# A change to a kernel

A Trainium2 kernel in raw Bass. Each change is traced through the code before it is run; then its result is given, and at the end why.

## The inputs

From the reference program:

~~~python
kernel_name = 'mk_seq_preln_d1_jaxref_r4_237fb2'
~~~

The reference program's inputs, by name, type and shape:

~~~text
L0_attn_x: float32 [4, 1024, 256]
L0_attn_wq: float32 [256, 1024]
L0_attn_wk_down: float32 [256, 64]
L0_attn_wv_down: float32 [256, 64]
L0_attn_wk_up: float32 [32, 128]
L0_attn_wv_up: float32 [32, 128]
L0_attn_wo: float32 [1024, 256]
L0_ffn_attn_mask: bool [1024, 1024]
L0_ffn_Wg: float32 [256, 16]
L0_ffn_Wq: float32 [16, 256, 64]
L0_ffn_bq: float32 [16, 64]
L0_ffn_Wkv: float32 [16, 256, 128]
L0_ffn_bkv: float32 [16, 128]
L0_ffn_Wo: float32 [16, 64, 256]
L0_ffn_bo: float32 [256]
L0_ffn_ln_g: float32 [256]
L0_ffn_ln_b: float32 [256]
~~~

## The kernel

This version passes the check below. Parts that the changes do not touch are left out, as marked.

~~~python
from contextlib import ExitStack
import concourse.bass as bass
from concourse import mybir
B, T, D = 4, 1024, 256
NH, NKV, DH, DL = 8, 2, 128, 32
HG = NH // NKV
P = 128
TT = T // P
CH = 512
NC = T // CH
CT = CH // P
ND = D // P
KS = 3 * DL
KM = KS + 2
EPS = 1e-5
# ... lines 16 to 31 left out
def mx_units():
    out = []
    for t in range(TT):
        w = (t % CT + 1) * P
        per = HG if HG * w <= 2 * CH else 2
        out += [(t, h, per, 1, w) for h in range(0, HG, per)]
        if t >= CT:
            out += [(t, h, 2, 0, CH) for h in range(0, HG, 2)]
    return out
MX = mx_units()
NMX = len(MX)
MX_C0 = sum(u[0] < CT for u in MX)
# ... lines 44 to 54 stand in the diff
    return [[u for u in uses if u not in names] for uses in window]
USES_AT = {
    FIRST: [without(WINDOW0, "sum1", "sT1", "rT1", "f2", "f3"), WINDOW1],
    MID: [WINDOW0, WINDOW1],
    LAST: [without(WINDOW0, "xT0", "xT1", "xT2", "xT3", "k0", "k1", "qa0", "qa1", "v"),
# ... lines 60 to 65 stand in the diff
    ACT, ALU, AX = mybir.ActivationFunctionType, mybir.AluOpType, mybir.AxisListType
    with ExitStack() as ctx:
        def sb(name, shape, dtype=F):
            return ctx.enter_context(nc.sbuf_tensor(name, shape, dtype))
        def ps(name, shape, dtype=F):
            return ctx.enter_context(nc.psum_tensor(name, shape, dtype))
        def sem(name):
            return ctx.enter_context(nc.semaphore(name))
        ident = sb("ident", [P, P])
# ... lines 75 to 81 stand in the diff
        wkd = sb("wkd", [P, ND, NKV * DL])
        wvd = sb("wvd", [P, ND, NKV * DL])
        wvo = sb("wvo", [P, NKV, D])
        upT = sb("upT", [P, 2, DL])
        up = sb("up", [DL, 2, DH])
        x = sb("x", [P, B, TT, D])
        xn = sb("xn", [P, TT, D])
        xnT = sb("xnT", [P, ND, T])
        q_hi = sb("q_hi", [P, T], R)
        q_lo = sb("q_lo", [P, T], R)
        k_hi = sb("k_hi", [NKV * DL, T], R)
        k_lo = sb("k_lo", [NKV * DL, T], R)
        v_both = sb("v_both", [P, TT, NKV * DL])
        qs = [sb(f"qs{g}", [KM, NC, HG, CH], R) for g in range(NKV)]
        ks = [sb(f"ks{g}", [KM, T], R) for g in range(NKV)]
        v = [sb(f"v{g}", [P, TT, DL]) for g in range(NKV)]
        pr = sb("pr", [P, 8, HG, CH])
        u_raw = sb("u_raw", [P, CH])
        s_raw = sb("s_raw", [P, CH])
        r_q = sb("r_q", [P, CT, HG])
        r_wide = sb("r_wide", [P, CT, HG, DL])
        uT = [sb(f"uT{g}", [P, T]) for g in range(NKV)]
        mx_part = sb("mx_part", [P, NC, 2, HG, CT])
# ... lines 105 to 133 stand in the diff
        mx_free = sem("mx_free")
        mx_step = sem("mx_step")
        max_ready = sem("max_ready")
        rows_in = sem("rows_in")
        st_full = sem("st_full")
        exp_done = sem("exp_done")
        diag_done = sem("diag_done")
        pair_done = sem("pair_done")
        pv_done = sem("pv_done")
        u_read = sem("u_read")
        wide_ready = sem("wide_ready")
        u_ready = sem("u_ready")
# ... lines 146 to 151 stand in the diff
        xn_ready = sem("xn_ready")
        x1_ready = sem("x1_ready")
        x1b_ready = sem("x1b_ready")
        y_ready = sem("y_ready")
        out_done = sem("out_done")
        carrier = sem("carrier")
        def flat(table):
            return [name for e in range(NE) for name in table[e]]
        def wait_apart(eng, *waits):
            for s, v in waits:
                eng.wait_ge(s, v)
                eng.sem_inc(carrier, 1)
        PV_AHEAD, PAIRS_AHEAD, U_AHEAD, Y_AHEAD = 3, 2, 1, 1
        def pv_count(w, tiles):
            return w * NE + (PV_AHEAD + tiles)
        def pair_count(w, pairs):
            return w * (NE // 2) + (PAIRS_AHEAD + pairs)
        def u_count(w, chunks):
            return w * NC + (U_AHEAD + chunks)
        def y_count(b, chunks):
            return b * NC + (Y_AHEAD + chunks)
        def uses_of(kind):
# ... lines 174 to 181 stand in the diff
        USES_ALL = uses_before(B - 1) + uses_of(LAST)
        def sum0_before(b, g, kind):
            if g:
                return use_no(b, 0, kind, "sum0")
            names = flat(USES_AT[MID][1])
            return uses_before(b) - (len(names) - names.index("sum0"))
# ... lines 188 to 204 stand in the diff
                    sp.dma_start(qs[g][piece * DL:(piece + 1) * DL, c, :, :].bitcast(F), src[:, s].bitcast(F)
                                 ).then_inc(qstack_in[g][c], 16)
            def stack_k(g, c):
                s = slice(c * CH, (c + 1) * CH)
# ... lines 209 to 229 stand in the diff
                if kind != FIRST:
                    put(b - 1, 1)
                wait_apart(sp, (st_full, w * NST + ST_END[7]),
                           (sh_read, use_no(b, 0, kind, "k0") + 1))
                stack_k(0, 0)
                wait_apart(sp, (sh_read, use_no(b, 0, kind, "qa0") + 1))
                stack_q(0, 0)
                wait_apart(sp, (st_full, w * NST + NST),
                           (sh_read, use_no(b, 0, kind, "k1") + 1))
                stack_k(0, 1)
                wait_apart(sp, (sh_read, use_no(b, 0, kind, "qa1") + 1))
                stack_q(0, 1)
                wait_apart(sp, (st_full, w * NST + (NST + ST_END[3])),
                           (sh_read, use_no(b, 1, kind, "qb0") + 1))
                stack_q(1, 0)
                wait_apart(sp, (st_full, w * NST + (NST + ST_END[7])))
                stack_k(1, 0)
                put(b, 0)
                wait_apart(sp, (st_full, w * NST + 2 * NST))
                stack_k(1, 1)
                wait_apart(sp, (sh_read, use_no(b, 1, kind, "qb1") + 1))
                stack_q(1, 1)
            def put(b, c):
                wait_apart(sp, (y_ready, y_count(b, c + 1)))
                sp.dma_start(out_d.rearrange("b (c t p) d -> b c p t d", c=NC, p=P)[b, c], y[:, :, :]
                             ).then_inc(out_done, 16)
            batch(0, FIRST)
            with sp.Fori(1, B - 1) as b:
                batch(b, MID)
            put(B - 2, 1)
            put(B - 1, 0)
            put(B - 1, 1)
            sp.wait_ge(out_done, 16 * y_count(B, 0))
# ... lines 263 to 270 stand in the diff
                off = first_query(c, kt)
                width = CH - off
                if n == 0 or ST[n - 1][0] != e:
                    if kt == 0:
                        pe.wait_ge(rows_in, w * 64 + 32 * (c + 1))
                if not (isinstance(w, int) and w == 0 and n < 2):
                    pe.wait_ge(exp_done, w * NST + (n - 1))
                nc.tensor.matmul(st_ps[n % 2][:, 0:nh * width], ks[g][0:KM, kt * P:(kt + 1) * P],
                                 qs[g][0:KM, c, h0:h0 + nh, off:CH], start=True, stop=True).then_inc(st_full, 1)
            def mx(w, bb, g, n):
                t, h0, nh, own, width = MX[n]
                if n == 0:
                    pe.wait_ge(qstack_in[g][0], (bb + 1) * 16 * 3)
                    pe.wait_ge(kstack_in[g][0], (bb + 1) * 16 * 3)
                if n == MX_C0:
                    pe.wait_ge(qstack_in[g][1], (bb + 1) * 16 * 3)
                    pe.wait_ge(kstack_in[g][1], (bb + 1) * 16 * 3)
# ... lines 288 to 290 left out
                k0 = (t // CT) * CH if own else 0
                bank = mx_ps[n % 2]
                for i in range(nh):
                    last = nc.tensor.matmul(bank[:, i * pitch:i * pitch + width],
                                            qs[g][0:KS, t // CT, h0 + i, t % CT * P:(t % CT + 1) * P],
                                            ks[g][0:KS, k0:k0 + width], start=True, stop=not own)
                    if own:
                        last = nc.tensor.matmul(bank[:, i * pitch + width - P:i * pitch + width],
                                                identb[:, :], maskb[:, :], start=False, stop=True)
                last.then_inc(mx_full, 1)
            def pv(w, g, e):
# ... lines 302 to 306 left out
                if kt == 0 and not (isinstance(w, int) and w == 0 and c == 0):
                    pe.wait_ge(u_read, u_count(w, c))
                if kt >= CT * c:
                    pe.wait_ge(diag_done, w * TT + (kt + 1))
                else:
                    pe.wait_ge(exp_done, w * NST + ST_END[e])
                for h in range(HG):
                    last = nc.tensor.matmul(u_ps[h * DL:(h + 1) * DL, off:CH], v[g][:, kt, :],
                                            pr[:, slot, h, off:CH], start=kt == 0, stop=kt == CT * (c + 1) - 1)
# ... lines 316 to 321 stand in the diff
                    for h in range(HG):
                        last = nc.tensor.matmul(sh_ps[h * DL:(h + 1) * DL, off:CH], ones[:, :],
# ... lines 324 to 369 stand in the diff
                        pe.wait_ge(u_ready, u_count(w, 1))
                    if c == 2:
                        pe.wait_ge(u_ready, u_count(w - 1, 2))
# ... lines 373 to 413 stand in the diff
                mx(0, 0, 0, i)
            def batch(b, kind):
                for g in range(NKV):
                    w = b * 2 + g
                    wn = b * 2 + (g + 1)
                    no_m = kind == LAST and g == 1
# ... lines 420 to 444 left out
            for i, name in enumerate(USES_END):
                fill(name, USES_ALL + i, 2 * B, 0, 0)
        @block.scalar
        def _(act):
            def exps(w, e, sum_before, between=None):
                c, kt = TILES[e]
                off = first_query(c, kt)
                width = CH - off
                slot = e // 2 if e % 2 == 0 else 6 + (e // 2) % 2
# ... lines 454 to 460 stand in the diff
                n0 = ST_END[e - 1] if e else 0
                for n in range(n0, ST_END[e]):
# ... lines 463 to 466 left out
                    nc.scalar.activation(pr[:, slot, h0:h0 + nh, off:CH],
                                         st_ps[n % 2][:, 0:nh * width].rearrange("p (h q) -> p h q", h=nh),
                                         ACT.Exp, scale=SCALE).then_inc(exp_done, 1)
            def copy_u(w, c):
                act.wait_ge(pv_done, pv_count(w, CT if c == 0 else NE))
                if not (isinstance(w, int) and w == 0 and c == 0):
# ... lines 473 to 534 stand in the diff
                    w = b * 2 + g
                    no_before = kind == FIRST and g == 0
                    sums = [None if no_before else sum0_before(b, g, kind),
                            None if no_before else use_no(b, g, kind, "sum1")]
# ... lines 539 to 551 left out
                        exps(b * 2 + 1, 0, use_no(b, 0, kind, "sum0"))
                    elif kind != LAST:
                        exps(b * 2 + 2, 0, use_no(b, 1, kind, "sum0"))
# ... lines 555 to 561 left out
        def _(dve):
            def maxima(w, n):
                t, h0, nh, own, width = MX[n]
                pitch = 2 * CH // nh if width * nh > CH else width
                dve.wait_ge(mx_full, w * NMX + (n + 1))
                nc.vector.tensor_reduce(mx_part[:, t // CT, own, h0:h0 + nh, t % CT],
                                        mx_ps[n % 2][:, 0:nh * pitch].rearrange("p (h k) -> p h k", h=nh)[:, :, 0:width],
# ... lines 569 to 575 stand in the diff
                                            ).then_inc(mx_step, 1)
                    dve.wait_ge(mx_step, w * 3 + 2)
                    m = mx_all[:, :, :]
                nc.vector.tensor_scalar(mx_split[:, 0, :, :], m, -1.0, None, ALU.mult).then_inc(mx_step, 1)
                dve.wait_ge(mx_step, w * 3 + (3 if c else 1))
# ... lines 581 to 619 stand in the diff
                wait_apart(dve, (sh_read, n + 1))
                for t in range(2 * j, 2 * j + 2):
                    last = nc.vector.bn_stats(st2[:, t % CT, :], x[:, b, t, :])
                if j % 2:
                    last.then_inc(ln_step, 1)
            def norm2_stats(steps):
                wait_apart(dve, (ln_step, steps + 1))
                for t in range(CT):
                    last = nc.vector.bn_aggr(mv2[:, t, :], st2[:, t, :])
                last.then_inc(ln_step, 1)
                dve.wait_ge(ln_step, steps + 2)
                nc.vector.tensor_scalar(var2[:, :], mv2[:, :, 1], 1.0 + EPS, EPS * EPS, ALU.mult, ALU.add
                                        ).then_inc(var_ready, 1)
            def norm2_apply(b, c, powers, steps):
                dve.wait_ge(out_done, y_count(b, c) * 16)
                for t in range(CT):
                    last = nc.vector.scalar_tensor_tensor(out=y[:, t, :], in0=x[:, b, c * CT + t, :], scalar=mv2[:, t, 0:1],
                                                          in1=lng[:, :], op0=ALU.subtract, op1=ALU.mult)
                last.then_inc(ln_step, 1)
                dve.wait_ge(ln_step, steps + 3)
                dve.wait_ge(rstd_ready, powers)
                dve.wait_ge(x1b_ready, b * NC + (c + 1))
                for t in range(CT):
                    last = nc.vector.scalar_tensor_tensor(out=y[:, t, :], in0=y[:, t, :], scalar=rstd2[:, t:t + 1],
                                                          in1=x1b[:, t, :], op0=ALU.mult, op1=ALU.add)
                last.then_inc(y_ready, 1)
            def low(name, n, nb):
# ... lines 647 to 661 stand in the diff
                nc.vector.memset(ks[g][KS:KM, :].bitcast(F), 1.0)
# ... lines 663 to 682 stand in the diff
                if name[0] in "kq":
                    low(name, n, b + 1)
                if name[:2] == "sT":
                    reciprocals(n)
                if name == "rT0":
                    divide(w, g, 0, n)
                if name == "rT1":
                    divide(w - 1, 1 - g, 1, n)
# ... lines 691 to 697 stand in the diff
                    no_m = kind == LAST and g == 1
                    for e in range(NE):
# ... lines 700 to 721 stand in the diff
                            norm2_apply(b - 1 if g == 0 else b, 1 - g, powers + 1, steps)
                            steps, powers = steps + 3, powers + 1
                return steps, powers
            batch(0, FIRST)
            with dve.Fori(1, B - 1) as b:
                batch(b, MID)
            steps, powers = batch(B - 1, LAST)
# ... lines 729 to 735 left out
        def _(pool):
            pool.sem_inc(pair_done, PAIRS_AHEAD)
            pool.sem_inc(y_ready, Y_AHEAD)
            pool.sem_inc(out_done, 16 * Y_AHEAD)
            nc.gpsimd.memset(ident[:, :], 0.0).then_inc(const_step, 1)
# ... lines 741 to 747 left out
            nc.gpsimd.tensor_copy(identb[:, :], ident[:, :]).then_inc(consts_ready, 1)
            def rsqrt(out, in_, n, count):
                pool.wait_ge(var_ready, count)
                nc.gpsimd.tensor_tensor(out, in_, minus_half[:, 0:n], ALU.pow).then_inc(rstd_ready, 1)
            def diagonal(w, e):
# ... lines 753 to 757 left out
                nc.gpsimd.affine_select(out=blk, in_=blk, compare_op=ALU.is_ge, fill=0.0, base=0,
                                        pattern=[[0, HG], [1, P]], channel_multiplier=-1).then_inc(diag_done, 1)
            def pair(w, e):
# ... lines 761 to 763 left out
                if kt >= CT * c:
                    pool.wait_ge(diag_done, w * TT + (kt + 1))
                else:
                    pool.wait_ge(exp_done, w * NST + ST_END[e])
                even = pr[:, e // 2, :, off:CH]
                nc.gpsimd.tensor_tensor(even, even, pr[:, 6 + (e // 2) % 2, :, off:CH], ALU.add).then_inc(pair_done, 1)
            def take_v(g):
                nc.gpsimd.tensor_copy(v[g][:, :, :], v_both[:, :, g * DL:(g + 1) * DL]).then_inc(v_ready, 1)
            def add_bias(b, c, reads):
                pool.wait_ge(sh_read, reads)
                pool.wait_ge(y_ready, y_count(b, c))
# ... lines 775 to 794 stand in the diff
                        if e % 2:
                            pair(w, e)
                        for name in USES_AT[kind][g][e]:
                            if name in ("f1", "f3"):
                                cc = int(name[1]) // 2
                                rsqrt(rstd2[:, :], var2[:, :], CT, powers + 1)
                                powers = powers + 1
                                add_bias(b - cc, cc, use_no(b, g, kind, name) + 1)
# ... lines 803 to 812 left out
            powers = batch(B - 1, LAST)
# ... lines 814 to 833 left out
~~~

## The check

Each version is built for the chip and then run in the instruction-level simulator with its race detector on. The run must end, and the outputs must be finite and agree with the reference within bounds. A version can fail by a data race, a semaphore race, a deadlock, NaN or inf, wrong values, a read of memory that it has not written, or a refusal by the build. The simulator fills memory that was never written with NaN and refuses most reads of bytes that still belong to an earlier tile. The race detector takes semaphore waits and drains, with what follows from them, as order. Queue order serves between TensorE's matmuls and transposes, except in the row-tile case below; on another engine it does not order a compute instruction's write after an earlier compute instruction's read, whatever the distance. It also counts as data races, when nothing orders them, two engines on one PSUM bank and 32-partition quadrant, reads included; two matmuls from different row tiles of one tiling mode into one bank and quadrant; and two Pool instructions in which different Q7 cores both read or both write the same 16 partitions, the cores being counted from each operand's start partition. A wait on an engine's compute instruction covers its earlier compute instructions. Most reads of SBUF or PSUM bytes last written under another tensor's name are refused, padding included.

## Change 1, to the kernel above

~~~diff
--- before.py
+++ after.py
@@ -44,11 +44,12 @@
 MX_AT = [1, 1, 1, 1, 1, 1, 2, 2, 2, 2, 3, 3]
 MX_FROM = [sum(MX_AT[:e]) for e in range(NE)]
 assert sum(MX_AT) == NMX and NMX % 2 == 0 and NST % 2 == 0 and NE == 12
-USES_START = ["wqT0", "wqT1", "wqT2", "wqT3", "upT", "wq", "wo", "xT0", "xT1", "k0", "qa0", "xT2", "xT3",
-              "k1", "qa1", "v", "qb0", "qb1", "m0"]
+USES_START = ["wqT0", "wqT1", "wqT2", "wqT3", "upT", "wq", "xT0", "xT1", "k0", "qa0", "xT2", "xT3",
+              "k1", "qa1", "wo", "v", "qb0", "qb1", "m0"]
+SETUP = USES_START.index("xT0")
 FIRST, MID, LAST = 0, 1, 2
-WINDOW0 = [[], ["m1", "sum1"], ["sT1"], ["rT1", "xT0"], ["f2", "xT1"], ["f3", "m0"], ["sum0", "xT2"],
-           ["sT0", "xT3"], ["rT0", "k0"], ["qa0", "k1"], ["v"], ["qa1"]]
+WINDOW0 = [[], ["m1", "sum1"], ["xT0", "sT1"], ["xT1", "rT1"], ["xT2", "f2"], ["f3", "m0"], ["xT3", "sum0"],
+           ["k0", "sT0"], ["qa0", "rT0"], ["k1"], ["qa1"], ["v"]]
 WINDOW1 = [[], ["m1", "sum1"], ["sT1"], ["rT1", "qb0"], ["qb1"], ["m0"], ["sum0"],
            ["sT0"], ["rT0"], ["f0"], ["f1"], []]
 def without(window, *names):
@@ -60,6 +61,7 @@
            without(WINDOW1, "qb0", "qb1", "m0")],
 }
 USES_END = ["sum1", "sT1", "rT1", "f2", "f3"]
+ADD_AT = {9: 6, 11: 8}
 APPLY_AT = [8, 11]
 def program(nc, x_d, wq_d, wkd_d, wvd_d, wku_d, wvu_d, wo_d, lng_d, lnb_d, out_d):
     F, R, BF = mybir.dt.float32, mybir.dt.float32r, mybir.dt.bfloat16
@@ -75,7 +77,7 @@
         identb = sb("identb", [P, P], BF)
         maskb = sb("maskb", [P, P], BF)
         ones = sb("ones", [P, DL])
-        minus_half = sb("minus_half", [P, TT])
+        minus_half = sb("minus_half", [P, B * TT])
         lng = sb("lng", [P, D])
         lnb = sb("lnb", [P, D])
         wqk = sb("wqk", [P, ND, NH * DL])
@@ -105,29 +107,34 @@
         mx_all = sb("mx_all", [P, HG, CT])
         mx_split = sb("mx_split", [P, 2, HG, CT], R)
         mx_row = sb("mx_row", [2 * HG * CT, P], R)
-        st1 = sb("st1", [P, TT, 6])
-        mv1 = sb("mv1", [P, TT, 2])
-        var1 = sb("var1", [P, TT])
-        rstd1 = sb("rstd1", [P, TT])
+        st1 = sb("st1", [P, B, TT, 6])
+        mv1 = sb("mv1", [P, B, TT, 2])
+        var1 = sb("var1", [P, B, TT])
+        rstd1 = sb("rstd1", [P, B, TT])
         st2 = sb("st2", [P, CT, 6])
         mv2 = sb("mv2", [P, CT, 2])
         var2 = sb("var2", [P, CT])
         rstd2 = sb("rstd2", [P, CT])
         x1b = sb("x1b", [P, CT, D])
         y = sb("y", [P, CT, D])
-        wq_in = pr[:, 0, :, :].rearrange("p a b -> p (a b)").rearrange("p (c n) -> p c n", c=ND)
+        wq_in_sb = pr[:, 0, :, :].rearrange("p a b -> p (a b)").rearrange("p (c n) -> p c n", c=ND)
         wo_in = pr[:, 1, :, :].rearrange("p a b -> p (a b)").rearrange("p (h n) -> p h n", h=NH)
         wqT = pr[:, 2, :, :].rearrange("p a b -> p (a b)").rearrange("p (h n) -> p h n", h=NH)
         mx_ps = [ps(f"mx_ps{i}", [P, 2 * CH]) for i in range(2)]
         st_ps = [ps(f"st_ps{i}", [P, CH]) for i in range(2)]
         u_ps = ps("u_ps", [P, CH])
         sh_ps = ps("sh_ps", [P, CH])
+        start_ps = [sh_ps, st_ps[0], st_ps[1], u_ps]
         weights_in = sem("weights_in")
+        wq_in = sem("wq_in")
+        wo_loaded = sem("wo_loaded")
+        ln_in = sem("ln_in")
         x0_in = sem("x0_in")
         x_in = sem("x_in")
         const_step = sem("const_step")
         consts_ready = sem("consts_ready")
         sh_full = sem("sh_full")
+        start_read = [sem(f"start_read{i}") for i in range(4)]
         sh_read = sem("sh_read")
         hi_ready = sem("hi_ready")
         mx_full = sem("mx_full")
@@ -146,6 +153,7 @@
         v_ready = sem("v_ready")
         qstack_in = [[sem(f"qstack_in{g}{c}") for c in range(NC)] for g in range(NKV)]
         kstack_in = [[sem(f"kstack_in{g}{c}") for c in range(NC)] for g in range(NKV)]
+        quad_done = sem("quad_done")
         ln_step = sem("ln_step")
         var_ready = sem("var_ready")
         rstd_ready = sem("rstd_ready")
@@ -174,8 +182,18 @@
             return sum(len(flat(USES_AT[kind][g])) for g in range(NKV))
         def uses_before(b):
             if isinstance(b, int) and b == 0:
-                return len(USES_START)
-            return (b - 1) * uses_of(MID) + (len(USES_START) + uses_of(FIRST))
+                return 0
+            return (b - 1) * uses_of(MID) + uses_of(FIRST)
+        def start_bank(name):
+            return start_ps[USES_START.index(name) % len(start_ps)]
+        def start_sem(name):
+            return start_read[USES_START.index(name) % len(start_ps)]
+        def start_full(name):
+            return USES_START.index(name) + 1
+        def wait_start(eng, name):
+            eng.wait_ge(start_sem(name), USES_START.index(name) // len(start_ps) + 1)
+        def sh_fills(n):
+            return n + (len(USES_START) + 1)
         def use_no(b, g, kind, name):
             before = len(flat(USES_AT[kind][0])) if g else 0
             return uses_before(b) + (before + flat(USES_AT[kind][g]).index(name))
@@ -188,17 +206,17 @@
         block = ctx.enter_context(nc.Block())
         @block.sync
         def _(sp):
-            sp.dma_start(x[:, 0, :, :], x_d[0].rearrange("(t p) d -> p t d", p=P)).then_inc(x0_in, 16)
-            sp.dma_start(wq_in, wq_d.rearrange("(c p) n -> p c n", p=P)).then_inc(weights_in, 16)
             sp.dma_start(up[:, 0, :], wku_d).then_inc(weights_in, 16)
             sp.dma_start(up[:, 1, :], wvu_d).then_inc(weights_in, 16)
+            sp.dma_start(wq_in_sb, wq_d.rearrange("(c p) n -> p c n", p=P)).then_inc(wq_in, 16)
+            sp.dma_start(x[:, 0, :, :], x_d[0].rearrange("(t p) d -> p t d", p=P)).then_inc(x0_in, 16)
             sp.dma_start(wkd[:, :, :], wkd_d.rearrange("(c p) n -> p c n", p=P)).then_inc(weights_in, 16)
             sp.dma_start(wvd[:, :, :], wvd_d.rearrange("(c p) n -> p c n", p=P)).then_inc(weights_in, 16)
-            sp.dma_start(wo_in, wo_d.rearrange("(h p) n -> p h n", p=P)).then_inc(weights_in, 16)
-            sp.dma_start(lng[:, :], lng_d[None, :].to_broadcast([P, D])).then_inc(weights_in, 16)
-            sp.dma_start(lnb[:, :], lnb_d[None, :].to_broadcast([P, D])).then_inc(weights_in, 16)
+            sp.dma_start(wo_in, wo_d.rearrange("(h p) n -> p h n", p=P)).then_inc(wo_loaded, 16)
             for b in range(1, B):
                 sp.dma_start(x[:, b, :, :], x_d[b].rearrange("(t p) d -> p t d", p=P)).then_inc(x_in, 16)
+            sp.dma_start(lng[:, :], lng_d[None, :].to_broadcast([P, D])).then_inc(ln_in, 16)
+            sp.dma_start(lnb[:, :], lnb_d[None, :].to_broadcast([P, D])).then_inc(ln_in, 16)
             def stack_q(g, c):
                 s = slice(c * CH, (c + 1) * CH)
                 for piece, src in enumerate((q_hi, q_hi, q_lo)):
@@ -209,21 +227,19 @@
                 for piece, src in enumerate((k_hi, k_lo, k_hi)):
                     sp.dma_start(ks[g][piece * DL:(piece + 1) * DL, s].bitcast(F),
                                  src[g * DL:(g + 1) * DL, s].bitcast(F)).then_inc(kstack_in[g][c], 16)
-            def after_use(name):
-                sp.wait_ge(sh_read, USES_START.index(name) + 1)
-            after_use("k0")
+            wait_start(sp, "k0")
             stack_k(0, 0)
-            after_use("qa0")
+            wait_start(sp, "qa0")
             stack_q(0, 0)
-            after_use("k1")
+            wait_start(sp, "k1")
             stack_k(0, 1)
-            after_use("qa1")
+            wait_start(sp, "qa1")
             stack_q(0, 1)
             stack_k(1, 0)
             stack_k(1, 1)
-            after_use("qb0")
+            wait_start(sp, "qb0")
             stack_q(1, 0)
-            after_use("qb1")
+            wait_start(sp, "qb1")
             stack_q(1, 1)
             def batch(b, kind):
                 w = b * 2
@@ -263,8 +279,14 @@
         @block.tensor
         def _(pe):
             def shared(n):
-                if not (isinstance(n, int) and n == 0):
+                if isinstance(n, int) and n == 0:
+                    wait_start(pe, USES_START[(len(USES_START) - 1) // 4 * 4])
+                else:
                     pe.wait_ge(sh_read, n)
+            def starting(name):
+                i = USES_START.index(name)
+                if i >= len(start_ps):
+                    wait_start(pe, USES_START[i - len(start_ps)])
             def st(w, g, n):
                 e, h0, nh = ST[n]
                 c, kt = TILES[e]
@@ -316,6 +338,9 @@
                 last.then_inc(pv_done, 1)
             def sums(w, c):
                 pairs = [e for e in range(0, NE, 2) if TILES[e][0] == c]
+                if c:
+                    pairs = [pairs[0], pairs[-1]]
+                    pe.wait_ge(quad_done, w + 1)
                 for e in pairs:
                     off = first_query(*TILES[e])
                     pe.wait_ge(pair_done, pair_count(w, e // 2 + 1))
@@ -324,46 +349,57 @@
                                                 pr[:, e // 2, h, off:CH], start=e == pairs[0], stop=e == pairs[-1])
                 return last
             def fill(name, n, w, wn, nb):
-                shared(n)
+                bank = sh_ps
+                if n is None:
+                    starting(name)
+                    bank = start_bank(name)
+                else:
+                    shared(n)
                 c = int(name[-1]) if name[-1].isdigit() else 0
                 kind = name.rstrip("0123456789")
                 if kind == "xT":
-                    pe.wait_ge(xn_ready, nb + 1)
+                    pe.wait_ge(xn_ready, nb * TT + (1 if n is None else 2 * c - 5))
                     for i in range(2):
                         for d in range(ND):
                             j = 2 * i + d
-                            last = nc.tensor.transpose(sh_ps[:, j * P:(j + 1) * P],
+                            last = nc.tensor.transpose(bank[:, j * P:(j + 1) * P],
                                                        xn[:, 2 * c + i, d * P:(d + 1) * P], ident[:, :])
                 elif kind == "k":
+                    if n is None:
+                        pe.wait_ge(weights_in, 4 * 16)
+                        wait_start(pe, f"xT{2 * c}")
+                        wait_start(pe, f"xT{2 * c + 1}")
                     for d in range(ND):
-                        last = nc.tensor.matmul(sh_ps[0:NKV * DL, :], wkd[:, d, :],
+                        last = nc.tensor.matmul(bank[0:NKV * DL, :], wkd[:, d, :],
                                                 xnT[:, d, c * CH:(c + 1) * CH], start=d == 0, stop=d == ND - 1)
                 elif kind in ("qa", "qb"):
+                    if n is None:
+                        wait_start(pe, "wq")
                     for d in range(ND):
                         gq = 0 if kind == "qa" else 1
-                        last = nc.tensor.matmul(sh_ps[:, :], wqk[:, d, gq * P:(gq + 1) * P],
+                        last = nc.tensor.matmul(bank[:, :], wqk[:, d, gq * P:(gq + 1) * P],
                                                 xnT[:, d, c * CH:(c + 1) * CH], start=d == 0, stop=d == ND - 1)
                 elif kind == "v":
                     for t in range(TT):
                         for d in range(ND):
-                            last = nc.tensor.matmul(sh_ps[:, t * NKV * DL:(t + 1) * NKV * DL],
+                            last = nc.tensor.matmul(bank[:, t * NKV * DL:(t + 1) * NKV * DL],
                                                     xnT[:, d, t * P:(t + 1) * P], wvd[:, d, :],
                                                     start=d == 0, stop=d == ND - 1)
                 elif kind == "m":
                     pe.wait_ge(max_ready, wn * NC + 1 if c == 0 else w * NC + 2)
-                    last = nc.tensor.transpose(sh_ps[0:2 * HG * CT, 0:P],
+                    last = nc.tensor.transpose(bank[0:2 * HG * CT, 0:P],
                                                mx_split[:, :, :, :].rearrange("p a h t -> p (a h t)").bitcast(F),
                                                ident[:, :])
                 elif kind == "sum":
                     last = sums(w - c, c)
                 elif kind == "sT":
                     for t in range(CT):
-                        last = nc.tensor.transpose(sh_ps[:, t * P:(t + 1) * P], s_raw[:, t * P:(t + 1) * P],
+                        last = nc.tensor.transpose(bank[:, t * P:(t + 1) * P], s_raw[:, t * P:(t + 1) * P],
                                                    ident[:, :])
                 elif kind == "rT":
                     pe.wait_ge(wide_ready, w * NC + (1 - c))
                     for t in range(CT):
-                        last = nc.tensor.transpose(sh_ps[:, t * P:(t + 1) * P],
+                        last = nc.tensor.transpose(bank[:, t * P:(t + 1) * P],
                                                    r_wide[:, t, :, :].rearrange("p h l -> p (h l)"), ident[:, :])
                 else:
                     if c == 0:
@@ -373,41 +409,48 @@
                     for i in range(2):
                         t = 2 * c + i
                         for gg in range(NKV):
-                            last = nc.tensor.matmul(sh_ps[:, i * D:(i + 1) * D], uT[gg][:, t * P:(t + 1) * P],
+                            last = nc.tensor.matmul(bank[:, i * D:(i + 1) * D], uT[gg][:, t * P:(t + 1) * P],
                                                     wvo[:, gg, :], start=gg == 0, stop=gg == NKV - 1)
                 last.then_inc(sh_full, 1)
             pe.sem_inc(pv_done, PV_AHEAD)
-            pe.wait_ge(weights_in, 8 * 16)
             pe.wait_ge(consts_ready, 2)
+            pe.wait_ge(wq_in, 16)
             for n in range(4):
-                shared(n)
+                starting(f"wqT{n}")
                 for i in range(2):
                     for d in range(ND):
                         j = 2 * i + d
-                        last = nc.tensor.transpose(sh_ps[:, j * P:(j + 1) * P],
-                                                   wq_in[:, d, (2 * n + i) * DH:(2 * n + i + 1) * DH], ident[:, :])
+                        last = nc.tensor.transpose(start_bank(f"wqT{n}")[:, j * P:(j + 1) * P],
+                                                   wq_in_sb[:, d, (2 * n + i) * DH:(2 * n + i + 1) * DH], ident[:, :])
                 last.then_inc(sh_full, 1)
-            shared(4)
+            pe.wait_ge(weights_in, 4 * 16)
+            starting("upT")
             for i in range(2):
-                last = nc.tensor.transpose(sh_ps[:, i * DL:(i + 1) * DL], up[:, i, :], ident[0:DL, 0:DL])
+                last = nc.tensor.transpose(start_bank("upT")[:, i * DL:(i + 1) * DL], up[:, i, :], ident[0:DL, 0:DL])
             last.then_inc(sh_full, 1)
-            shared(5)
+            starting("wq")
+            wait_start(pe, "wqT3")
+            wait_start(pe, "wqT2")
+            wait_start(pe, "upT")
             for d in range(ND):
                 for h in range(NH):
-                    last = nc.tensor.matmul(sh_ps[:, d * D + h * DL:d * D + (h + 1) * DL],
+                    last = nc.tensor.matmul(start_bank("wq")[:, d * D + h * DL:d * D + (h + 1) * DL],
                                             wqT[:, h, d * P:(d + 1) * P], upT[:, 0, :], start=True, stop=True)
             last.then_inc(sh_full, 1)
-            shared(6)
-            for h in range(NH):
-                gg, j = h // HG, h % HG
-                last = nc.tensor.matmul(sh_ps[j * DL:(j + 1) * DL, gg * D:(gg + 1) * D], upT[:, 1, :],
-                                        wo_in[:, h, :], start=True, stop=True)
-            last.then_inc(sh_full, 1)
-            for n, name in enumerate(USES_START[7:], 7):
+            for name in USES_START[SETUP:]:
+                if name == "wo":
+                    starting("wo")
+                    pe.wait_ge(wo_loaded, 16)
+                    for h in range(NH):
+                        gg, j = h // HG, h % HG
+                        last = nc.tensor.matmul(start_bank("wo")[j * DL:(j + 1) * DL, gg * D:(gg + 1) * D],
+                                                upT[:, 1, :], wo_in[:, h, :], start=True, stop=True)
+                    last.then_inc(sh_full, 1)
+                    continue
                 if name == "m0":
                     for i in range(MX_C0):
                         mx(0, 0, 0, i)
-                fill(name, n, 0, 0, 0)
+                fill(name, None, 0, 0, 0)
             for n in range(ST_END[0]):
                 st(0, 0, n)
             for i in range(MX_C0, NMX):
@@ -454,7 +497,7 @@
                 first = isinstance(w, int) and w == 0
                 if e % 2 == 0:
                     if not first:
-                        act.wait_ge(sh_full, sum_before + 1)
+                        act.wait_ge(sh_full, sh_fills(sum_before))
                 elif not (first and e < 4):
                     act.wait_ge(pv_done, pv_count(w, e - 3))
                     act.wait_ge(pair_done, pair_count(w, e // 2 - 1))
@@ -473,62 +516,64 @@
                     act.wait_ge(u_ready, u_count(w, c))
                 nc.scalar.activation(u_raw[:, :], u_ps[:, :], ACT.Copy).then_inc(u_read, 1)
             def read(name, n, w, g, nb):
+                bank = sh_ps if n is not None else start_bank(name)
+                done = sh_read if n is not None else start_sem(name)
                 c = int(name[-1]) if name[-1].isdigit() else 0
                 kind = name.rstrip("0123456789")
                 if kind in ("sT", "rT", "f"):
                     return
-                act.wait_ge(sh_full, n + 1)
+                act.wait_ge(sh_full, start_full(name) if n is None else sh_fills(n))
                 if kind == "xT":
                     dst = xnT[:, :, 2 * c * P:2 * (c + 1) * P].rearrange("p d (i q) -> p i d q", i=2)
-                    nc.scalar.activation(dst, sh_ps[:, :].rearrange("p (i d q) -> p i d q", i=2, d=ND), ACT.Copy
-                                         ).then_inc(sh_read, 1)
+                    nc.scalar.activation(dst, bank[:, :].rearrange("p (i d q) -> p i d q", i=2, d=ND), ACT.Copy
+                                         ).then_inc(done, 1)
                 elif kind == "k":
                     for gg in range(NKV):
                         if not (isinstance(nb, int) and nb == 0):
                             act.wait_ge(kstack_in[gg][c], nb * 16 * 3)
-                    nc.scalar.activation(k_hi[:, c * CH:(c + 1) * CH], sh_ps[0:NKV * DL, :], ACT.Copy
+                    nc.scalar.activation(k_hi[:, c * CH:(c + 1) * CH], bank[0:NKV * DL, :], ACT.Copy
                                          ).then_inc(hi_ready, 1)
                 elif kind in ("qa", "qb"):
                     if kind == "qb":
                         act.wait_ge(qstack_in[0][c], (nb + 1) * 16 * 3)
                     elif not (isinstance(nb, int) and nb == 0):
                         act.wait_ge(qstack_in[1][c], nb * 16 * 3)
-                    nc.scalar.activation(q_hi[:, c * CH:(c + 1) * CH], sh_ps[:, :], ACT.Copy
+                    nc.scalar.activation(q_hi[:, c * CH:(c + 1) * CH], bank[:, :], ACT.Copy
                                          ).then_inc(hi_ready, 1)
                 elif kind == "sum":
-                    nc.scalar.activation(s_raw[:, :], sh_ps[:, :], ACT.Copy).then_inc(sh_read, 1)
+                    nc.scalar.activation(s_raw[:, :], bank[:, :], ACT.Copy).then_inc(done, 1)
                 elif kind == "v":
                     if not (isinstance(nb, int) and nb == 0):
                         act.wait_ge(v_ready, nb * 2)
-                    nc.scalar.activation(v_both[:, :, :].rearrange("p t n -> p (t n)"), sh_ps[:, :], ACT.Copy
-                                         ).then_inc(sh_read, 1)
+                    nc.scalar.activation(v_both[:, :, :].rearrange("p t n -> p (t n)"), bank[:, :], ACT.Copy
+                                         ).then_inc(done, 1)
                 else:
                     wm, gm = (w + 1, 1 - g) if c == 0 else (w, g)
                     if not (isinstance(wm, int) and wm == 0 and c == 0):
                         act.wait_ge(rows_in, wm * 64 + 32 * c)
-                    nc.scalar.activation(mx_row[:, :], sh_ps[0:2 * HG * CT, 0:P], ACT.Copy).then_inc(sh_read, 1)
-                    act.wait_ge(sh_read, n + 1)
+                    nc.scalar.activation(mx_row[:, :], bank[0:2 * HG * CT, 0:P], ACT.Copy).then_inc(done, 1)
+                    if n is None:
+                        wait_start(act, name)
+                    else:
+                        act.wait_ge(sh_read, n + 1)
                     for part in range(2):
                         act.dma_start(qs[gm][KS + part:KS + part + 1, c, :, :].rearrange("p h q -> p (h q)")
                                       .rearrange("p (r q) -> p r q", q=P).bitcast(F),
                                       mx_row[part * HG * CT:(part + 1) * HG * CT, :].bitcast(F)
                                       ).then_inc(rows_in, 16)
+            def setup(name, dst, src):
+                act.wait_ge(sh_full, start_full(name))
+                nc.scalar.activation(dst, src, ACT.Copy).then_inc(start_sem(name), 1)
             for n in range(4):
-                act.wait_ge(sh_full, n + 1)
-                nc.scalar.activation(wqT[:, 2 * n:2 * n + 2, :].rearrange("p h n -> p (h n)"), sh_ps[:, :], ACT.Copy
-                                     ).then_inc(sh_read, 1)
-            act.wait_ge(sh_full, 5)
-            nc.scalar.activation(upT[:, :, :].rearrange("p a l -> p (a l)"), sh_ps[:, 0:2 * DL], ACT.Copy
-                                 ).then_inc(sh_read, 1)
-            act.wait_ge(sh_full, 6)
-            nc.scalar.activation(wqk[:, :, :].rearrange("p d (g l h) -> p (d g) h l", g=NKV, h=HG),
-                                 sh_ps[:, :].rearrange("p (a h l) -> p a h l", h=HG, l=DL), ACT.Copy
-                                 ).then_inc(sh_read, 1)
-            act.wait_ge(sh_full, 7)
-            nc.scalar.activation(wvo[:, :, :].rearrange("p g n -> p (g n)"), sh_ps[:, :], ACT.Copy
-                                 ).then_inc(sh_read, 1)
-            for n, name in enumerate(USES_START[7:], 7):
-                read(name, n, -1, 1, 0)
+                setup(f"wqT{n}", wqT[:, 2 * n:2 * n + 2, :].rearrange("p h n -> p (h n)"), start_bank(f"wqT{n}")[:, :])
+            setup("upT", upT[:, :, :].rearrange("p a l -> p (a l)"), start_bank("upT")[:, 0:2 * DL])
+            setup("wq", wqk[:, :, :].rearrange("p d (g l h) -> p (d g) h l", g=NKV, h=HG),
+                  start_bank("wq")[:, :].rearrange("p (a h l) -> p a h l", h=HG, l=DL))
+            for name in USES_START[SETUP:]:
+                if name == "wo":
+                    setup("wo", wvo[:, :, :].rearrange("p g n -> p (g n)"), start_bank("wo")[:, :])
+                else:
+                    read(name, None, -1, 1, 0)
             exps(0, 0, None)
             def batch(b, kind):
                 for g in range(NKV):
@@ -569,7 +614,8 @@
                                         AX.X, ALU.max).then_inc(mx_free, 1)
             def split_max(w, c, uses_done):
                 dve.wait_ge(mx_free, w * NMX + (NMX if c else MX_C0))
-                dve.wait_ge(sh_full, uses_done)
+                if not (isinstance(uses_done, int) and uses_done == 0):
+                    dve.wait_ge(sh_full, uses_done)
                 m = mx_part[:, 0, 1, :, :]
                 if c:
                     nc.vector.tensor_tensor(mx_all[:, :, :], mx_part[:, 1, 0, :, :], mx_part[:, 1, 1, :, :], ALU.max
@@ -581,39 +627,47 @@
                 nc.vector.scalar_tensor_tensor(out=mx_split[:, 1, :, :], in0=m, scalar=-1.0,
                                                in1=mx_split[:, 0, :, :].bitcast(F), op0=ALU.mult, op1=ALU.subtract
                                                ).then_inc(max_ready, 1)
-            def norm1_stats(bb, half, steps):
-                for t in range(half * CT, (half + 1) * CT):
-                    last = nc.vector.bn_stats(st1[:, t, :], x[:, bb, t, :])
-                if half:
-                    last.then_inc(ln_step, 1)
-                    wait_apart(dve, (ln_step, steps + 1))
+            def norm1_stats(b0, b1, count):
+                for b in range(b0, b1):
                     for t in range(TT):
-                        last = nc.vector.bn_aggr(mv1[:, t, :], st1[:, t, :])
-                    last.then_inc(ln_step, 1)
-                    dve.wait_ge(ln_step, steps + 2)
-                    nc.vector.tensor_scalar(var1[:, :], mv1[:, :, 1], EPS, None, ALU.add).then_inc(var_ready, 1)
-            def norm1_apply(bb, powers):
-                dve.wait_ge(rstd_ready, powers)
-                for t in range(TT):
-                    last = nc.vector.tensor_scalar(xn[:, t, :], x[:, bb, t, :], mv1[:, t, 0:1], rstd1[:, t:t + 1],
-                                                   ALU.subtract, ALU.mult)
+                        last = nc.vector.bn_stats(st1[:, b, t, :], x[:, b, t, :])
+                last.then_inc(ln_step, 1)
+                dve.wait_ge(ln_step, 2 * count - 1)
+                for b in range(b0, b1):
+                    for t in range(TT):
+                        last = nc.vector.bn_aggr(mv1[:, b, t, :], st1[:, b, t, :])
+                last.then_inc(ln_step, 1)
+                dve.wait_ge(ln_step, 2 * count)
+                nc.vector.tensor_scalar(var1[:, b0:b1, :], mv1[:, b0:b1, :, 1], EPS, None, ALU.add
+                                        ).then_inc(var_ready, 1)
+            def norm1_apply(bb, tiles):
+                for t in tiles:
+                    last = nc.vector.tensor_scalar(xn[:, t, :], x[:, bb, t, :], mv1[:, bb, t, 0:1],
+                                                   rstd1[:, bb, t:t + 1], ALU.subtract, ALU.mult)
                 last.then_inc(xn_ready, 1)
+            def add_pair(w, e, h):
+                if h == 0:
+                    dve.wait_ge(pair_done, pair_count(w, e // 2 + 1))
+                first = pr[:, CT // 2, h, :]
+                last = nc.vector.tensor_tensor(first, first, pr[:, e // 2, h, :], ALU.add)
+                if e == 8 and h == HG - 1:
+                    last.then_inc(quad_done, 1)
             def reciprocals(n):
-                dve.wait_ge(sh_full, n + 1)
+                dve.wait_ge(sh_full, sh_fills(n))
                 nc.vector.reciprocal(r_q[:, :, :], sh_ps[:, :].rearrange("p (t h l) -> p t h l", t=CT, h=HG)[:, :, :, 0]
                                      ).then_inc(sh_read, 1)
                 dve.wait_ge(sh_read, n + 1)
                 nc.vector.tensor_copy(r_wide[:, :, :, :], r_q[:, :, :, None].to_broadcast([P, CT, HG, DL])
                                       ).then_inc(wide_ready, 1)
             def divide(w, g, c, n):
-                dve.wait_ge(sh_full, n + 1)
+                dve.wait_ge(sh_full, sh_fills(n))
                 dve.wait_ge(u_read, u_count(w, c + 1))
                 nc.vector.tensor_tensor(uT[g][:, c * CH:(c + 1) * CH], sh_ps[:, :], u_raw[:, :], ALU.mult
                                         ).then_inc(sh_read, 1)
                 dve.wait_ge(sh_read, n + 1)
                 dve.sem_inc(u_ready, 1)
             def residual(b, j, n):
-                dve.wait_ge(sh_full, n + 1)
+                dve.wait_ge(sh_full, sh_fills(n))
                 two = x[:, b, 2 * j:2 * j + 2, :]
                 nc.vector.tensor_tensor(two, sh_ps[:, :].rearrange("p (i d) -> p i d", i=2), two, ALU.add
                                         ).then_inc(sh_read, 1)
@@ -647,15 +701,17 @@
                 c = int(name[-1])
                 kind = name.rstrip("0123456789")
                 order = ["k0", "qa0", "k1", "qa1", "qb0", "qb1"]
-                dve.wait_ge(sh_full, n + 1)
+                bank = sh_ps if n is not None else start_bank(name)
+                done = sh_read if n is not None else start_sem(name)
+                dve.wait_ge(sh_full, start_full(name) if n is None else sh_fills(n))
                 dve.wait_ge(hi_ready, nb * len(order) + (order.index(name) + 1))
                 s = slice(c * CH, (c + 1) * CH)
                 if kind == "k":
-                    nc.vector.tensor_tensor(k_lo[:, s], sh_ps[0:NKV * DL, :], k_hi[:, s].bitcast(F), ALU.subtract
-                                            ).then_inc(sh_read, 1)
+                    nc.vector.tensor_tensor(k_lo[:, s], bank[0:NKV * DL, :], k_hi[:, s].bitcast(F), ALU.subtract
+                                            ).then_inc(done, 1)
                 else:
-                    nc.vector.tensor_tensor(q_lo[:, s], sh_ps[:, :], q_hi[:, s].bitcast(F), ALU.subtract
-                                            ).then_inc(sh_read, 1)
+                    nc.vector.tensor_tensor(q_lo[:, s], bank[:, :], q_hi[:, s].bitcast(F), ALU.subtract
+                                            ).then_inc(done, 1)
             dve.sem_inc(u_ready, U_AHEAD)
             dve.sem_inc(u_read, U_AHEAD)
             for g in range(NKV):
@@ -663,20 +719,23 @@
             nc.vector.memset(ones[:, :], 1.0)
             nc.vector.memset(minus_half[:, :], -0.5).then_inc(consts_ready, 1)
             dve.wait_ge(x0_in, 16)
-            norm1_stats(0, 0, 0)
-            norm1_stats(0, 1, 0)
-            norm1_apply(0, 1)
-            for n, name in enumerate(USES_START):
+            norm1_stats(0, 1, 1)
+            dve.wait_ge(rstd_ready, 1)
+            norm1_apply(0, range(TT))
+            for name in USES_START:
                 if name[0] in "kq":
-                    low(name, n, 0)
-                if name == "m0":
-                    for i in range(MX_C0):
-                        maxima(0, i)
-                    split_max(0, 0, n)
+                    low(name, None, 0)
+                if name == "qb0":
+                    dve.wait_ge(x_in, 16 * (B - 1))
+                    norm1_stats(1, B, 2)
+            for i in range(MX_C0):
+                maxima(0, i)
+            split_max(0, 0, 0)
             for i in range(MX_C0, NMX):
                 maxima(0, i)
-            split_max(0, 1, USES_START.index("m0") + 1)
-            dve.wait_ge(x_in, 16 * (B - 1))
+            split_max(0, 1, start_full("m0"))
+            dve.wait_ge(rstd_ready, 2)
+            dve.wait_ge(ln_in, 2 * 16)
             def use(name, b, g, kind):
                 n = use_no(b, g, kind, name)
                 w = b * 2 + g
@@ -691,7 +750,7 @@
                 if name[0] == "f":
                     residual(b - int(name[1]) // 2, int(name[1]), n)
             def batch(b, kind):
-                steps, powers = (2, 1) if kind == FIRST else (b * 8 - 1, b * 3)
+                steps, powers = (4, 2) if kind == FIRST else (b * 6 + 1, b * 2 + 1)
                 for g in range(NKV):
                     w = b * 2 + g
                     wn = b * 2 + (g + 1)
@@ -700,22 +759,20 @@
                         units = [] if no_m else list(range(MX_FROM[e], MX_FROM[e] + MX_AT[e]))
                         names = list(USES_AT[kind][g][e])
                         for part in range(4):
+                            if g == 0 and e < 2 and kind != LAST:
+                                norm1_apply(b + 1, [4 * e + part])
                             if part == 1 and names:
                                 use(names.pop(0), b, g, kind)
                             if part != 1 and units:
                                 maxima(wn, units.pop(0))
+                            if e in ADD_AT:
+                                add_pair(w, ADD_AT[e], part)
                             if part == 3 and names:
                                 use(names.pop(0), b, g, kind)
                         if MX_FROM[e] < MX_C0 <= MX_FROM[e] + MX_AT[e] and not no_m:
-                            split_max(wn, 0, use_no(b, g, kind, "m1") + 1)
+                            split_max(wn, 0, sh_fills(use_no(b, g, kind, "m1")))
                         if e == NE - 1 and not no_m:
-                            split_max(wn, 1, use_no(b, g, kind, "m0") + 1)
-                        if g == 0 and kind != LAST:
-                            if e < 2:
-                                norm1_stats(b + 1, e, steps)
-                            if e == 2:
-                                norm1_apply(b + 1, powers + 1)
-                                steps, powers = steps + 2, powers + 1
+                            split_max(wn, 1, sh_fills(use_no(b, g, kind, "m0")))
                         if ("f3" if g == 0 else "f1") in USES_AT[kind][g][e]:
                             norm2_stats(steps)
                         if e == APPLY_AT[g] and (g or kind != FIRST):
@@ -775,20 +832,19 @@
                 nc.gpsimd.tensor_tensor(x1b[:, :, :], x[:, b, c * CT:(c + 1) * CT, :], lnb[:, None, :].to_broadcast([P, CT, D]), ALU.add
                                         ).then_inc(x1b_ready, 1)
             pool.wait_ge(consts_ready, 2)
-            pool.wait_ge(weights_in, 16 * 8)
-            rsqrt(rstd1[:, :], var1[:, :], TT, 1)
-            pool.wait_ge(sh_read, USES_START.index("v") + 1)
+            rsqrt(rstd1[:, 0, :], var1[:, 0, :], TT, 1)
+            wait_start(pool, "v")
             take_v(0)
             take_v(1)
+            rsqrt(rstd1[:, 1:B, :].rearrange("p b t -> p (b t)"), var1[:, 1:B, :].rearrange("p b t -> p (b t)"),
+                  (B - 1) * TT, 2)
+            pool.wait_ge(ln_in, 2 * 16)
             diagonal(0, 0)
             def batch(b, kind):
-                powers = 1 if kind == FIRST else b * 3
+                powers = 2 if kind == FIRST else b * 2 + 1
                 for g in range(NKV):
                     w = b * 2 + g
                     for e in range(1, NE):
-                        if g == 0 and e == 2 and kind != LAST:
-                            rsqrt(rstd1[:, :], var1[:, :], TT, powers + 1)
-                            powers = powers + 1
                         c, kt = TILES[e]
                         if kt >= CT * c:
                             diagonal(w, e)
~~~

### Trace

1. Hunks in order.
 - `USES_START` is reordered, with `SETUP` = 6. `WINDOW0` is reshuffled.
 - `ADD_AT` is new. `minus_half` is widened, and `st1`, `mv1`, `var1`, `rstd1` gain a batch axis.
 - `start_ps` puts start fills in `sh_ps`, `st_ps[0]`, `st_ps[1]`, `u_ps`. New semaphores are `start_read`, `wq_in`, `wo_loaded`, `ln_in`, `quad_done`.
 - `uses_before` restarts at 0 and `sh_fills` adds 20.
 - SP loads are reordered, and SP, PE, ACT, DVE and Pool adopt start waits.
 - `sums` for c=1 uses two pairs plus `quad_done`. `xn_ready` counts tiles.
 - `norm1_stats` is hoisted, `norm1_apply` is spread over tiles, and `add_pair` is new on DVE. Steps and powers are renumbered.

2. Start banks. The indices are wqT0..3 = 0..3, upT 4, wq 5, xT0 6, xT1 7, k0 8, qa0 9, xT2 10, xT3 11, k1 12, qa1 13, wo 14, v 15, qb0 16, qb1 17, m0 18. `starting` waits for use i-4, the previous holder of the bank. `wait_start` value i//4+1 gives upT 2, k0 3 and qb0 5. `start_read[0]` is raised by ACT, ACT, DVE, DVE, DVE. Could two increments be unordered? Each fill waits for the preceding release, so they are chained. `start_read[1]` (ACT, ACT, DVE, DVE, DVE) is chained the same way, and the other two are ACT only.

3. Start data. wq reads `wqT` and `upT`: wqT1 comes by `starting`, wqT3, wqT2 and upT by explicit waits, and wqT0 by upT's `starting`. k0 waits xT0, xT1 and `weights_in` 64, which is exactly up twice, wkd and wvd. k1 waits xT2 and xT3. qa waits wq. wo waits `wo_loaded`. v follows k1 and the weights wait. In the k and q uses DVE reads the bank after `hi_ready`, so ACT and DVE do not meet there.

4. Leaving the start. Does `st(0,0,0)` overwrite `st_ps[0]` while qb1 is being read? m0 waits `max_ready` 1, which DVE raises after `low("qb1")`. The first `st` waits `rows_in` 32, raised by DMAs issued after ACT waited for its m0 copy, which covers ACT's qb1 copy and frees `st_ps[1]`. `u_ps` was v's, and the first pv waits `diag_done`, after exps that follow ACT's v copy. `sh_ps`: `shared(0)` waits USES_START[16] = qb0. All four banks are closed.

5. Counts. `sh_fills(n)` = n+20: 19 start fills plus n+1, correct for index 0. `uses_before(1)` = `uses_of(FIRST)`. Release n waits `sh_read` >= n, now zero-based. `split_max(0,1,19)` follows the m0 transpose. `split_max(0,0,0)` skips a wait, yet nothing has read `mx_split`. xn: start gives 1, each batch gives 8. xT c for nb needs 1+8(nb-1)+2c+2 = 8nb+2c-5, the printed value.

6. LayerNorm counters. Start leaves `ln_step` 4, `var_ready` 2 and `rstd_ready` 2. FIRST runs one norm2 to (7,3), and MID at b=1 begins (7,3). MID adds (6,2) to (13,5), matching b=2. Pool's 2 and 2b+1 agree. `x_in` DMAs are queued on SP before any SP wait, so DVE's wait at qb0 can end. Pool blocks on `var_ready` 2 after `take_v`, and DVE does not need Pool to get there.

7. WINDOW0 order. MID: xT0 e2, xT1 e3, xT2 e4, xT3 e6, k0 e7, qa0 e8, k1 e9, qa1 e10, v e11. It matches DVE's `order` and SP's stack sequence. `s_raw` between sum1 and sT1 now has xT0 between, and cumulative `sh_read` still covers it. ACT overwrites `xnT` after qb1's fill of the previous window. DVE overwrites `xn` from e=0, having passed the sT0 `sh_full` wait (start: k1's), later than xT3's transposes.

8. `add_pair`. Pairs for c=1 are e=4,6,8,10 in slots 2,3,4,5. At e=9 slot 3 goes into slot 2, after `pair_count(w,4)`. At e=11 slot 4 goes in, after `pair_count(w,5)`. Tile e=8 has off 0, so slot 4 is full width. Slot 5 starts at 256 and is added by PE as `pairs[-1]`, with start on slot 2. The sum is complete. Whether `pair` waits for pv stands in left-out lines 761-763, which the change does not alter.

9. Is the second add ordered after the first on DVE? Queue order alone is not to be relied on. Windows with maxima: e=11 part 0 runs unit 17, and PE's two-bank use of `mx_free` (its wait is in left-out lines) would imply reduction 15, issued in e=10 after the e=9 adds. LAST g=1 has no maxima, but f1 at e=10 has `wait_apart(dve, (sh_read, n + 1))`, raised by DVE's own residual, which covers all e=9 adds.

10. Reuse of slots 2..4. The next window's even exps wait for the sum1 fill, and that fill waits `quad_done` >= w, raised by the last add of window w-1. USES_END asks 2B, and 2B windows raise it. Does PE e=1 starve DVE e=11? DVE needs only pair(9), which precedes Pool's e=10 rsqrt, and PE's mx units of e=11, whose third needs the part 0 reduction. No cycle appears.

11. Overwritten aliases: slot 0 (`wq_in_sb`), 1 (`wo_in`), 2 (`wqT`) are first hit by exps after ACT has waited for the wq and wo fills.

12. Space, bytes per partition: constants 1280, lng/lnb 2048, wqk 2048, wkd/wvd 1024, wvo 2048, upT 256, up 1024, x 32768, xn and xnT 16384, q and k 16384, v_both 2048, qs 32768, ks 8192, v 2048, pr 65536, u/s_raw 4096, r_q 64, r_wide 2048, uT 8192, mx 960, st1 to rstd1 1280, st2 to rstd2 160, x1b and y 8192. The total is 210848. The Trainium skill's SBUF page gives about 208 KiB usable. It fits by about 2,000.

13. Operands. `minus_half[:, 0:24]` matches the flattened [P,24] slices. `add_pair` is SBUF only, starting at partition 0. `mv1[:, bb, t, 0:1]` and `rstd1[:, bb, t:t+1]` become pointer scalars at a loop-dependent offset. The Trainium skill's scalar-operand section allows [P,1] pointers but does not say whether a register-held offset is accepted. This stays a small build risk. Their values are ordered by `rstd_ready` 2.

14. Weighing: no failure was found in counts, banks, orders or space. The riskiest new access is DVE's in-place update of slot 2, closed by `pe.wait_ge(quad_done, w + 1)` and the `pair_done` wait. The residual doubts are the dynamic pointer scalars and the left-out lines. The forecast is a pass.

Verdict before the run: it passes the check (chance of passing: 80 in 100).

### Result

The version passed the check.

## Why change 1 passed

A near version failed with a semaphore race:

~~~text
SemaphoreRace: PE (I-280) waits for semaphore $100 weights_in >= 64, which can be met by SP (I-56) (incremented it to 48), SP (I-57) (incremented it to 64) and also by SP (I-62) (incremented it to 80), SP (I-63) (incremented it to 96): on hardware the wait may pass after either.
~~~

From that version to this one:

~~~diff
--- before.py
+++ after.py
@@ -128,5 +128,6 @@
         weights_in = sem("weights_in")
         wq_in = sem("wq_in")
-        wo_sem = sem("wo_sem")
+        wo_loaded = sem("wo_loaded")
+        ln_in = sem("ln_in")
         x0_in = sem("x0_in")
         x_in = sem("x_in")
@@ -212,9 +213,9 @@
             sp.dma_start(wkd[:, :, :], wkd_d.rearrange("(c p) n -> p c n", p=P)).then_inc(weights_in, 16)
             sp.dma_start(wvd[:, :, :], wvd_d.rearrange("(c p) n -> p c n", p=P)).then_inc(weights_in, 16)
-            sp.dma_start(wo_in, wo_d.rearrange("(h p) n -> p h n", p=P)).then_inc(wo_sem, 16)
+            sp.dma_start(wo_in, wo_d.rearrange("(h p) n -> p h n", p=P)).then_inc(wo_loaded, 16)
             for b in range(1, B):
                 sp.dma_start(x[:, b, :, :], x_d[b].rearrange("(t p) d -> p t d", p=P)).then_inc(x_in, 16)
-            sp.dma_start(lng[:, :], lng_d[None, :].to_broadcast([P, D])).then_inc(weights_in, 16)
-            sp.dma_start(lnb[:, :], lnb_d[None, :].to_broadcast([P, D])).then_inc(weights_in, 16)
+            sp.dma_start(lng[:, :], lng_d[None, :].to_broadcast([P, D])).then_inc(ln_in, 16)
+            sp.dma_start(lnb[:, :], lnb_d[None, :].to_broadcast([P, D])).then_inc(ln_in, 16)
             def stack_q(g, c):
                 s = slice(c * CH, (c + 1) * CH)
@@ -440,5 +441,5 @@
                 if name == "wo":
                     starting("wo")
-                    pe.wait_ge(wo_sem, 16)
+                    pe.wait_ge(wo_loaded, 16)
                     for h in range(NH):
                         gg, j = h // HG, h % HG
@@ -735,5 +736,5 @@
             split_max(0, 1, start_full("m0"))
             dve.wait_ge(rstd_ready, 2)
-            dve.wait_ge(weights_in, 6 * 16)
+            dve.wait_ge(ln_in, 2 * 16)
             def use(name, b, g, kind):
                 n = use_no(b, g, kind, name)
@@ -838,5 +839,5 @@
             rsqrt(rstd1[:, 1:B, :].rearrange("p b t -> p (b t)"), var1[:, 1:B, :].rearrange("p b t -> p (b t)"),
                   (B - 1) * TT, 2)
-            pool.wait_ge(weights_in, 16 * 6)
+            pool.wait_ge(ln_in, 2 * 16)
             diagonal(0, 0)
             def batch(b, kind):
~~~

The easiest place to break is PE's partial wait on the loads, `pe.wait_ge(weights_in, 4 * 16)`. It means "both `up` rows, `wkd` and `wvd` have landed" only if every other increment of that semaphore is ordered after the wait or after those four. `.then_inc(ln_in, 16)` on the `lng` and `lnb` loads keeps that true. `wq_in`, `x0_in`, `x_in` and `wo_loaded` take the other loads.

In the near version `lng` and `lnb` still incremented `weights_in`, six increments in all. The message names PE (I-280) waiting for `weights_in >= 64`, with SP (I-56) and (I-57) reaching 48 and 64 and SP (I-62) and (I-63) reaching 80 and 96. Those last two are likely the `lng` and `lnb` loads.

The deciding rule is in the message: different increments must not be able to meet one wait. The DMA skill page agrees: completion is not FIFO per issuing engine, and DMAs in flight on a shared semaphore can fill each other's count. Harm on a chip is not run.

The kernel before the change put eight loads on `weights_in`, but waited only for the full total, `8 * 16`, so no subset could satisfy it. Here DVE and Pool wait for the full total of `ln_in`, `2 * 16`. The rename of `wo_sem` is inert.

The trace in hindsight. The forecast was right. Step 3 decided the semaphore point: `weights_in` 64 is "exactly up twice, wkd and wvd", recounted as 4 × 16. It did not go on to name `ln_in` as what keeps the count exact, and step 14 ranked the slot 2 update as the riskiest place.

Step 6 is false in "DVE does not need Pool to get there": `dve.wait_ge(rstd_ready, 1)` stands earlier on that path. Pool's first `rsqrt` meets it before `take_v`, so no cycle follows.

Step 12's 210848 bytes recompute. Steps 8 and 9 rest partly on left-out lines, for tile order, `pair` and the `mx_free` wait. The pass settles step 13's build doubt about pointer scalars in the loop.

To carry over. When a change turns a wait for all loads into a wait for some of them, count every DMA that increments that semaphore anywhere in the kernel. A wait below the total is sound only if no later load can supply part of the count.
